# A change to a kernel

A Trainium2 kernel in raw Bass. Each change is traced through the code before it is run; then its result is given, and at the end why.

## The inputs

From the reference program:

~~~python
kernel_name = 'mk_conv_seq_d1_conv_nhwc512_4b5a4b'
_drawn_inputs = setup_inputs
def setup_inputs(seed: int = 0):
    np.random.seed(seed)
    _w = jnp.asarray
    def _rec_inputs():
        import jax
        import jax.numpy as jnp
        _gk = jax.random.key(seed)
        x = 7.22e-05 + 1 * jax.random.normal(jax.random.fold_in(_gk, 1), (8, 32, 64, 512), jnp.float32)
        return x
    x = _rec_inputs()
    def _L0_conv_setup():
        import jax, jax.numpy as jnp
        import numpy as np
        IN_DIM = 512
        REDUCED = IN_DIM // 8
        B, C, H, W = (8, 32, 64, IN_DIM)
        key = jax.random.key(seed)
        ks = jax.random.split(key, 9)
        s_in = 1.0 / np.sqrt(IN_DIM)
        inp = {'x': jax.random.normal(ks[0], (B, C, H, W), dtype=jnp.float32), 'wq': jax.random.uniform(ks[1], (IN_DIM, REDUCED), jnp.float32, -s_in, s_in), 'bq': jax.random.uniform(ks[2], (REDUCED,), jnp.float32, -s_in, s_in), 'wk': jax.random.uniform(ks[3], (IN_DIM, REDUCED), jnp.float32, -s_in, s_in), 'bk': jax.random.uniform(ks[4], (REDUCED,), jnp.float32, -s_in, s_in), 'wv': jax.random.uniform(ks[5], (IN_DIM, IN_DIM), jnp.float32, -s_in, s_in), 'bv': jax.random.uniform(ks[6], (IN_DIM,), jnp.float32, -s_in, s_in), 'wo': jax.random.uniform(ks[7], (IN_DIM, IN_DIM), jnp.float32, -s_in, s_in), 'bo': jax.random.uniform(ks[8], (IN_DIM,), jnp.float32, -s_in, s_in)}
        return inp
    _L0_conv_all = _L0_conv_setup()
    _L0_conv_in = {k: v for k, v in _L0_conv_all.items() if k in ('wq', 'bq', 'wk', 'bk', 'wv', 'bv', 'wo', 'bo', )}
    del _L0_conv_all
    return {
        "x": x,
        "L0_conv_wq": _L0_conv_in["wq"],
        "L0_conv_bq": _L0_conv_in["bq"],
        "L0_conv_wk": _L0_conv_in["wk"],
        "L0_conv_bk": _L0_conv_in["bk"],
        "L0_conv_wv": _L0_conv_in["wv"],
        "L0_conv_bv": _L0_conv_in["bv"],
        "L0_conv_wo": _L0_conv_in["wo"],
        "L0_conv_bo": _L0_conv_in["bo"],
    }
def setup_inputs(seed=0):
    import zlib
    import numpy as np
    out = dict(_drawn_inputs(seed))
    spreads = {}
    factors = {'L0_conv_bq': 7.045, 'L0_conv_bk': 8.0, 'L0_conv_bv': 3.793}
    for name, (base, spread) in spreads.items():
        noise = np.random.default_rng([zlib.crc32(name.encode()), seed]).standard_normal(out[name].shape)
        drawn = base * np.exp(spread * noise) if base else spread * noise
        out[name] = jnp.asarray(drawn.astype(out[name].dtype))
    for name, factor in factors.items():
        out[name] = (out[name] * factor).astype(out[name].dtype)
    return out
~~~

## The kernel

This version passes the check below. Lines that stand in the diff are not repeated here, as marked.

~~~python
# ... lines 1 to 16 stand in the diff
    NC = N // CH
    TPC = CH // P
# ... lines 19 to 27 stand in the diff
            return ctx.enter_context(nc.sbuf_tensor(name, shape, dt))
        def pb(name):
            return ctx.enter_context(nc.psum_tensor(name, [P, 512], fp32))
# ... lines 31 to 36 stand in the diff
        v_lo = sb("v_lo", [P, NT, D], fp32r)
        k_hl = sb("k_hl", [P, N], fp32r)
        k_one = sb("k_one", [P, N], fp32r)
        q_hh = sb("q_hh", [P, N], fp32r)
        q_lm = sb("q_lm", [P, N], fp32r)
        q_next = sb("q_next", [P, CH], fp32r)
        w_hi = sb("w_hi", [P, KT, D], fp32r)
        w_lo = sb("w_lo", [P, KT, D], fp32r)
        wkq_hi = sb("wkq_hi", [P, KT, P], fp32r)
        wkq_lo = sb("wkq_lo", [P, KT, P], fp32r)
        prob = [sb(f"prob{i}", [P, CH], fp32) for i in range(2)]
        prob_hi = [sb(f"prob_hi{i}", [P, CH], fp32r) for i in range(2)]
        prob_lo = [sb(f"prob_lo{i}", [P, CH], fp32r) for i in range(2)]
        psum_keys = sb("psum_keys", [P, CH], fp32)
        bias_row = sb("bias_row", [P, D], fp32)
        ident = sb("ident", [P, P], fp32)
        ones = sb("ones", [P, P], fp32)
        bkq = sb("bkq", [P, 1], fp32)
        bv_col = sb("bv_col", [P, KT], fp32)
        maxes = sb("maxes", [P, TPC, NC], fp32)
        neg_max = sb("neg_max", [P, TPC], fp32)
# ... lines 58 to 83 stand in the diff
        s_wkq_hi = sem("s_wkq_hi")
# ... lines 85 to 91 stand in the diff
        s_kq_hi = sem("s_kq_hi")
        s_kq_lo = sem("s_kq_lo")
        s_v_ps = sem("s_v_ps")
        s_v_hi = sem("s_v_hi")
        s_v_lo = sem("s_v_lo")
        s_xbias = sem("s_xbias")
        s_max_ps = sem("s_max_ps")
        s_max = sem("s_max")
        s_neg_max = sem("s_neg_max")
        s_row_ps = sem("s_row_ps")
        s_row = sem("s_row")
        s_q_next = sem("s_q_next")
        s_s_ps = sem("s_s_ps")
        s_prob_hi = sem("s_prob_hi")
        s_prob = sem("s_prob")
        s_prob_lo = sem("s_prob_lo")
        s_keysum = sem("s_keysum")
        s_sum_ps = sem("s_sum_ps")
        s_inv = sem("s_inv")
        s_o_ps = sem("s_o_ps")
        s_o_free = sem("s_o_free")
        block = ctx.enter_context(nc.Block())
        def read(ap):
            return ap.bitcast(fp32)
        def chunk(c):
# ... lines 117 to 156 stand in the diff
            nc.gpsimd.memset(ones[:, :], 1.0).then_inc(s_ident, 1)
            pool.wait_ge(s_ident, 2)
            nc.gpsimd.affine_select(out=ident[:, :], in_=ident[:, :], compare_op=ALU.not_equal, fill=1.0,
                                    base=0, pattern=[[-1, P]], channel_multiplier=1).then_inc(s_ident, 1)
            pool.wait_ge(s_bias, 1)
            def sum_keys(b, u, m):
                sums = b * NC * (NT - 1) + u * (NT - 1) + m - 1
                if m > 1:
                    pool.wait_ge(s_keysum, sums)
                pool.wait_ge(s_prob, b * NC * NT + u * NT + m + 1)
                before = prob[0] if m == 1 else psum_keys
                nc.gpsimd.tensor_tensor(psum_keys[:, :], before[:, :], prob[m % 2][:, :],
# ... lines 169 to 175 stand in the diff
                    for m in range(1, NT):
                        sum_keys(b, u, m)
                for m in range(1, NT):
# ... lines 179 to 194 stand in the diff
                for dst, src in ((k_hl[0:R, s], 0), (k_one[0:R, s], 0), (q_hh[R:P, s], R), (q_hh[0:R, s], R)):
                    nc.scalar.activation(dst, kq_ps[src:src + R, :], ACT.Identity,
# ... lines 197 to 203 stand in the diff
                nc.scalar.activation(prob_hi[m % 2][:, :], s_ps[m % 2][:, :], ACT.Exp).then_inc(s_prob_hi, 1)
                if m >= 2:
                    act.wait_ge(s_prob_lo, n - 1)
                    act.wait_ge(s_keysum, b * NC * (NT - 1) + u * (NT - 1) + max(m - 2, 1))
                elif m == 0 and not first_unit:
# ... lines 209 to 230 stand in the diff
            dve.wait_ge(s_wkq_hi, 1)
# ... lines 232 to 253 stand in the diff
                    dve.wait_ge(s_kq_hi, b * 4 * NC + 4 * c + 2 * n + 2)
                    nc.vector.scalar_tensor_tensor(out=dst, in0=kq_ps[r:r + R, :], scalar=bkq[r:r + R, :],
                                                   in1=read(hi), op0=ALU.add,
# ... lines 257 to 263 stand in the diff
                    ins.then_inc(s_o_free, 1)
            def part_max(b, u, i):
                n = b * NC * NT + u * NT + i
                dve.wait_ge(s_max_ps, n + 1)
                nc.vector.tensor_reduce(maxes[:, i % TPC, i // TPC:i // TPC + 1], m_ps[i % 2][:, :],
                                        AX.X, ALU.max).then_inc(s_max, 1)
            def whole_max(b, u):
                dve.wait_ge(s_max, b * NC * NT + u * NT + NT)
                nc.vector.tensor_reduce(neg_max[:, :], maxes[:, :, :], AX.X, ALU.max,
                                        negate=True).then_inc(s_neg_max, 1)
            def max_row(b, u):
                dve.wait_ge(s_row_ps, b * NC + u + 1)
                nc.vector.tensor_copy(q_lm[R:R + 1, chunk(u)], row_ps[R:R + 1, :]).then_inc(s_row, 1)
            def prob_low(b, u, m):
                n = b * NC * NT + u * NT + m
                dve.wait_ge(s_prob, n + 1)
                nc.vector.tensor_tensor(prob_lo[m % 2][:, :], prob[m % 2][:, :], read(prob_hi[m % 2][:, :]),
                                        ALU.subtract).then_inc(s_prob_lo, 1)
            def finish(b, u, j):
                dve.wait_ge(s_o_ps, b * NT + u * TPC + j + 1)
# ... lines 284 to 305 stand in the diff
                dve.wait_ge(s_inv, b * NC + u + 1)
                finish(b, u, 0)
                if not last:
# ... lines 309 to 355 stand in the diff
            nc.tensor.matmul(s_ps[0][:, :], ones[0:1, :], bo_row, start=False, stop=True).then_inc(s_bias_ps, 1)
            pe.wait_ge(s_wkq_lo, 1)
# ... lines 358 to 374 stand in the diff
                for k in range(KT):
                    mm = product3(kq_ps[:, :], wkq_hi[:, k, :], wkq_lo[:, k, :], xt_hi[c % 2][:, k, :],
# ... lines 377 to 389 stand in the diff
                if i >= 2:
                    pe.wait_ge(s_max, b * NC * NT + u * NT + i - 1)
                j, c = i % TPC, i // TPC
                nc.tensor.matmul(m_ps[i % 2][:, :], q[:, j * P:(j + 1) * P], k_hl[:, c * CH:(c + 1) * CH],
                                 start=True, stop=True).then_inc(s_max_ps, 1)
            def turn_max(b, u):
                pe.wait_ge(s_neg_max, b * NC + u + 1)
                for j in range(TPC):
                    mm = nc.tensor.matmul(row_ps[:, j * P:(j + 1) * P],
                                          neg_max[:, j:j + 1].to_broadcast([P, P]), ident[:, :],
                                          start=True, stop=True)
                mm.then_inc(s_row_ps, 1)
            def scores(b, u, m, first_unit=False):
                n = b * NC * NT + u * NT + m
                if m >= 2 or (m == 0 and not first_unit):
                    pe.wait_ge(s_prob, n - 1)
                if m == 0:
                    pe.wait_ge(s_row, b * NC + u + 1)
                s = slice(m * P, (m + 1) * P)
                nc.tensor.matmul(s_ps[m % 2][:, :], k_hl[:, s], q_hh[:, chunk(u)], start=True, stop=False)
                nc.tensor.matmul(s_ps[m % 2][:, :], k_one[0:R + 1, s], q_lm[0:R + 1, chunk(u)],
                                 start=False, stop=True).then_inc(s_s_ps, 1)
            def weigh_v(b, u, m):
                n = b * NC * NT + u * NT + m
                first, last = m == 0, m == NT - 1
                hi, lo = prob_hi[m % 2], prob_lo[m % 2]
                pe.wait_ge(s_prob_hi, n + 1)
                if not last:
                    for j in range(TPC):
                        js = slice(j * P, (j + 1) * P)
                        if first:
                            pe.wait_ge(s_o_free, b * FREES + u * TPC + j + 1)
                        nc.tensor.matmul(o_ps[j][:, :], hi[:, js], v_hi[:, m, :], start=first, stop=False)
                        nc.tensor.matmul(o_ps[j][:, :], hi[:, js], v_lo[:, m, :], start=False, stop=False)
                    pe.wait_ge(s_prob_lo, n + 1)
                    for j in range(TPC):
                        nc.tensor.matmul(o_ps[j][:, :], lo[:, j * P:(j + 1) * P], v_hi[:, m, :],
                                         start=False, stop=False)
                    return
                pe.wait_ge(s_prob_lo, n + 1)
                for j in range(TPC):
                    js = slice(j * P, (j + 1) * P)
                    product3(o_ps[j][:, :], hi[:, js], lo[:, js], v_hi[:, m, :], v_lo[:, m, :],
                             False, True).then_inc(s_o_ps, 1)
                    if j == 0:
                        sum_rows(b, u)
            def sum_rows(b, u):
                pe.wait_ge(s_keysum, (b * NC + u + 1) * (NT - 1))
                for j in range(TPC):
                    mm = nc.tensor.matmul(sum_ps[:, j:j + 1], psum_keys[:, j * P:(j + 1) * P], ones[:, 0:1],
                                          start=True, stop=True)
                mm.then_inc(s_sum_ps, 1)
            def unit(b, u, last):
                i = 0
                for m in range(NT):
                    if m < NT - 1:
                        scores(b, u, m + 1)
# ... lines 447 to 453 stand in the diff
                            i += 1
# ... lines 455 to 484 stand in the diff
    from concourse import mybir as _mybir
# ... lines 486 to 496 stand in the diff
~~~

## The check

Each version is built for the chip and then run in the instruction-level simulator with its race detector on. The run must end, and the outputs must be finite and agree with the reference within bounds. A version can fail by a data race, a semaphore race, a deadlock, NaN or inf, wrong values, a read of memory that it has not written, or a refusal by the build. The simulator fills memory that was never written with NaN and refuses most reads of bytes that still belong to an earlier tile.

## Change 1, to the kernel above

~~~diff
--- before.py
+++ after.py
@@ -1,16 +1,15 @@
 import concourse.bass as bass
 from concourse import mybir
 from contextlib import ExitStack
-def attention_block(nc, x, wq, bq, wk, bk, wv, bv, wo, bo, out):
+def attention_block(nc, x, xT, wkq, bkq_dram, wvT, bv, wo, bo, out):
     fp32 = mybir.dt.float32
     fp32r = mybir.dt.float32r
     ALU = mybir.AluOpType
     ACT = mybir.ActivationFunctionType
     AX = mybir.AxisListType
     P = 128
-    B, H1, H2, D = x.shape
-    N = H1 * H2
-    R = wq.shape[1]
+    B, N, D = x.shape
+    R = wkq.shape[1] // 2
     KT = D // P
     NT = N // P
     CH = 512
@@ -19,9 +18,10 @@
     LAST = NC - 1
     FREES = TPC + NT
     assert 2 * R == P and NC * CH == N and KT * P == D and D == CH
-    x_v = x.rearrange("b h w d -> b (h w) d").rearrange("b (c t p) d -> b c p t d", c=NC, p=P)
-    out_v = out.rearrange("b h w d -> b (h w) d").rearrange("b (c t p) d -> b c p t d", c=NC, p=P)
-    MAX_AT = [2 if m in (1, 3, 5, 7) else 1 for m in range(12)] + [0] * (NT - 12)
+    x_v = x.rearrange("b (c p t) d -> b c p t d", c=NC, p=P)
+    out_v = out.rearrange("b (c p t) d -> (b c) p t d", c=NC, p=P)
+    MAX_AT = [2 if 2 <= m < 8 else 1 if 8 <= m < 12 else 0 for m in range(NT)]
+    X_AT = 4
     ROW_AT = 14
     with ExitStack() as ctx:
         def sb(name, shape, dt):
@@ -31,6 +31,7 @@
         def sem(name):
             return ctx.enter_context(nc.semaphore(name))
         xnat = sb("xnat", [P, NT, D], fp32)
+        xt_in = sb("xt_in", [P, KT, CH], fp32)
         xt_hi = [sb(f"xt_hi{i}", [P, KT, CH], fp32r) for i in range(2)]
         xt_lo = [sb(f"xt_lo{i}", [P, KT, CH], fp32r) for i in range(2)]
         v_hi = sb("v_hi", [P, NT, D], fp32r)
@@ -58,26 +59,23 @@
         inv_sum = sb("inv_sum", [P, TPC], fp32)
         wkq_in = prob[0][:, :].rearrange("p (t n) -> p t n", t=KT)
         bo_row = psum_keys[0:1, :]
-        wv_in = xnat[:, 4:8, :]
+        wvT_in = xnat[:, 4:8, :]
         wo_in = xnat[:, 8:12, :]
-        wvT = xnat[:, 12:16, :]
         o_ps = [pb(f"o_ps{i}") for i in range(TPC)]
         s_ps = [pb(f"s_ps{i}") for i in range(2)]
         m_ps = [pb(f"m_ps{i}") for i in range(2)]
-        t_ps = o_ps[0:2]
-        v_ps = o_ps[2:4]
+        v_ps = o_ps
         kq_ps = s_ps[1]
         row_ps = m_ps[0]
         sum_ps = m_ps[1]
-        s_wv_in = sem("s_wv_in")
-        s_wo_in = sem("s_wo_in")
+        s_w_in = sem("s_w_in")
+        s_b_in = sem("s_b_in")
         s_wkq_in = sem("s_wkq_in")
+        s_xt_in = sem("s_xt_in")
         s_x_in = [sem(f"s_x_in{c}") for c in range(NC)]
         s_stored = [sem(f"s_stored{c}") for c in range(NC)]
         s_ident = sem("s_ident")
         s_const = sem("s_const")
-        s_wvT_ps = sem("s_wvT_ps")
-        s_wvT = sem("s_wvT")
         s_w_ps = sem("s_w_ps")
         s_w_hi = sem("s_w_hi")
         s_w_lo = sem("s_w_lo")
@@ -85,7 +83,6 @@
         s_wkq_lo = sem("s_wkq_lo")
         s_bias_ps = sem("s_bias_ps")
         s_bias = sem("s_bias")
-        s_t_ps = sem("s_t_ps")
         s_xt_hi = sem("s_xt_hi")
         s_xt_lo = sem("s_xt_lo")
         s_kq_ps = sem("s_kq_ps")
@@ -117,40 +114,54 @@
             return bass.ds(c * CH, CH)
         @block.sync
         def _(sp):
-            sp.dma_start(wv_in, wv.rearrange("(t p) n -> p t n", p=P)).then_inc(s_wv_in, 16)
-            for half, (w, b) in enumerate(((wk, bk), (wq, bq))):
-                sp.dma_start(wkq_in[:, :, half * R:(half + 1) * R],
-                             w.rearrange("(t p) r -> p t r", p=P)).then_inc(s_wkq_in, 16)
-                sp.dma_start(bkq[half * R:(half + 1) * R, :],
-                             b.rearrange("(r a) -> r a", a=1)).then_inc(s_wkq_in, 16)
-            sp.dma_start(xnat[:, 0:TPC, :], x_v[0, 0]).then_inc(s_x_in[0], 16)
-            sp.dma_start(wo_in, wo.rearrange("(t p) n -> p t n", p=P)).then_inc(s_wo_in, 16)
+            def next_xT(b, c):
+                sp.wait_ge(s_xt_lo, b * NT + c * KT)
+                sp.dma_start(xt_in[:, :, :], xT[b, c].rearrange("p (k n) -> p k n", k=KT)).then_inc(s_xt_in, 16)
+            sp.dma_start(wvT_in, wvT.rearrange("(t p) n -> p t n", p=P)).then_inc(s_w_in, 16)
+            sp.dma_start(wo_in, wo.rearrange("(t p) n -> p t n", p=P)).then_inc(s_w_in, 16)
+            sp.dma_start(wkq_in, wkq.rearrange("(t p) r -> p t r", p=P)).then_inc(s_wkq_in, 16)
+            sp.dma_start(bkq[:, :], bkq_dram.rearrange("(r a) -> r a", a=1)).then_inc(s_wkq_in, 16)
+            sp.dma_start(xt_in[:, :, :], xT[0, 0].rearrange("p (k n) -> p k n", k=KT)).then_inc(s_xt_in, 16)
             for t in range(KT):
                 sp.dma_start(bv_col[:, t:t + 1],
-                             bv[t * P:(t + 1) * P].rearrange("(r a) -> r a", a=1)).then_inc(s_wo_in, 16)
-            sp.dma_start(bo_row, bo.rearrange("(a n) -> a n", a=1)).then_inc(s_wo_in, 16)
-            sp.wait_ge(s_wvT_ps, KT)
-            sp.dma_start(xnat[:, 4:8, :], x_v[0, 1]).then_inc(s_x_in[1], 16)
+                             bv[t * P:(t + 1) * P].rearrange("(r a) -> r a", a=1)).then_inc(s_b_in, 16)
+            sp.dma_start(bo_row, bo.rearrange("(a n) -> a n", a=1)).then_inc(s_b_in, 16)
+            sp.dma_start(xnat[:, 0:TPC, :], x_v[0, 0]).then_inc(s_x_in[0], 16)
+            sp.dma_start(xnat[:, 12:16, :], x_v[0, 3]).then_inc(s_x_in[3], 16)
+            next_xT(0, 1)
             sp.wait_ge(s_w_ps, KT)
             sp.wait_ge(s_bias_ps, 1)
+            sp.dma_start(xnat[:, 4:8, :], x_v[0, 1]).then_inc(s_x_in[1], 16)
             sp.dma_start(xnat[:, 8:12, :], x_v[0, 2]).then_inc(s_x_in[2], 16)
-            sp.dma_start(xnat[:, 12:16, :], x_v[0, 3]).then_inc(s_x_in[3], 16)
             def store(b, c):
+                n = b * NC + c if isinstance(b, int) else sp.snap(b * NC + c)
                 sp.wait_ge(s_o_free, b * FREES + TPC + (c + 1) * TPC)
-                sp.dma_start(out_v[b, c], xnat[:, c * TPC:(c + 1) * TPC, :]).then_inc(s_stored[c], 16)
+                sp.dma_start(out_v[n], xnat[:, c * TPC:(c + 1) * TPC, :]).then_inc(s_stored[c], 16)
             def load(b, c):
-                sp.wait_ge(s_stored[c], b * 16 + 16)
-                sp.dma_start(xnat[:, c * TPC:(c + 1) * TPC, :], x_v[b + 1, c]).then_inc(s_x_in[c], 16)
+                sp.wait_ge(s_stored[c], b * 16)
+                sp.dma_start(xnat[:, c * TPC:(c + 1) * TPC, :], x_v[b, c]).then_inc(s_x_in[c], 16)
             with sp.Fori(0, B - 1) as b:
-                for c in range(NC):
-                    store(b, c)
-                    if c >= 1:
-                        load(b, c - 1)
-                load(b, LAST)
+                next_xT(b, 2)
+                next_xT(b, 3)
+                next_xT(b + 1, 0)
+                store(b, 0)
+                store(b, 1)
+                load(b + 1, 0)
+                store(b, 2)
+                load(b + 1, 1)
+                next_xT(b + 1, 1)
+                store(b, LAST)
+                load(b + 1, 2)
+                load(b + 1, LAST)
+            next_xT(B - 1, 2)
+            next_xT(B - 1, 3)
+            for c in range(LAST):
+                store(B - 1, c)
+            for j in range(TPC):
+                sp.wait_ge(s_o_free, (B - 1) * FREES + TPC + LAST * TPC + j + 1)
+                sp.dma_start(out_v[B * NC - 1, :, j, :], xnat[:, LAST * TPC + j, :]).then_inc(s_stored[LAST], 16)
             for c in range(NC):
-                store(B - 1, c)
-            for c in range(NC):
-                sp.wait_ge(s_stored[c], 16 * B)
+                sp.wait_ge(s_stored[c], 16 * B if c < LAST else 16 * (B - 1 + TPC))
         @block.gpsimd
         def _(pool):
             nc.gpsimd.memset(ident[:, :], 0.0).then_inc(s_ident, 1)
@@ -169,7 +180,8 @@
                                         ALU.add).then_inc(s_keysum, 1)
             with pool.Fori(0, B) as b:
                 for t in range(NT):
-                    pool.wait_ge(s_t_ps, b * NT + t + 1)
+                    if t % TPC == 0:
+                        pool.wait_ge(s_x_in[t // TPC], b * 16 + 16)
                     nc.gpsimd.tensor_tensor(xnat[:, t, :], xnat[:, t, :], bias_row[:, :],
                                             ALU.add).then_inc(s_xbias, 1)
                 with pool.Fori(0, LAST) as u:
@@ -179,16 +191,15 @@
                     sum_keys(b, LAST, m)
         @block.scalar
         def _(act):
-            act.wait_ge(s_wkq_in, 64)
+            act.wait_ge(s_wkq_in, 32)
             nc.scalar.copy(wkq_hi[:, :, :], wkq_in).then_inc(s_wkq_hi, 1)
             for t in range(KT):
                 act.wait_ge(s_w_ps, t + 1)
                 nc.scalar.copy(w_hi[:, t, :], o_ps[t][:, :]).then_inc(s_w_hi, 1)
-            def x_high(b, t):
-                act.wait_ge(s_t_ps, b * NT + t + 1)
-                c, i = t // TPC, t % TPC
-                nc.scalar.copy(xt_hi[c % 2][:, :, i * P:(i + 1) * P],
-                               t_ps[t % 2][:, :].rearrange("p (k n) -> p k n", k=KT)).then_inc(s_xt_hi, 1)
+            def x_high(b, c, k):
+                if k == 0:
+                    act.wait_ge(s_xt_in, b * 16 * NC + 16 * c + 16)
+                nc.scalar.copy(xt_hi[c % 2][:, k, :], xt_in[:, k, :]).then_inc(s_xt_hi, 1)
             def kq_high(b, c):
                 s = slice(c * CH, (c + 1) * CH)
                 act.wait_ge(s_kq_ps, b * NC + c + 1)
@@ -197,7 +208,7 @@
                                          bias=bkq[src:src + R, :]).then_inc(s_kq_hi, 1)
             def v_high(b, t):
                 act.wait_ge(s_v_ps, b * NT + t + 1)
-                nc.scalar.copy(v_hi[:, t, :], v_ps[t % 2][:, :]).then_inc(s_v_hi, 1)
+                nc.scalar.copy(v_hi[:, t, :], v_ps[t % TPC][:, :]).then_inc(s_v_hi, 1)
             def exps(b, u, m, first_unit=False):
                 n = b * NC * NT + u * NT + m
                 act.wait_ge(s_s_ps, n + 1)
@@ -209,22 +220,29 @@
                     act.wait_ge(s_keysum, b * NC * (NT - 1) + u * (NT - 1) - 1)
                 nc.scalar.activation(prob[m % 2][:, :], s_ps[m % 2][:, :], ACT.Exp).then_inc(s_prob, 1)
             act.wait_ge(s_wkq_lo, 1)
-            with act.Fori(0, B) as b:
-                for i in range(TPC):
-                    x_high(b, i)
+            for k in range(KT):
+                x_high(0, 0, k)
+            def batch(b, last_batch):
                 for c in range(NC):
                     kq_high(b, c)
                     for i in range(TPC):
-                        if c < LAST:
-                            x_high(b, (c + 1) * TPC + i)
+                        if c < LAST and i >= 2:
+                            x_high(b, c + 1, 2 * i - 4)
+                            x_high(b, c + 1, 2 * i - 3)
+                        if c == LAST and i == TPC - 1:
+                            exps(b, 0, 0, first_unit=True)
                         v_high(b, c * TPC + i)
-                exps(b, 0, 0, first_unit=True)
                 with act.Fori(0, LAST) as u:
                     for m in range(1, NT):
                         exps(b, u, m)
                     exps(b, u + 1, 0)
                 for m in range(1, NT):
                     exps(b, LAST, m)
+                    if not last_batch and X_AT <= m < X_AT + KT:
+                        x_high(b + 1, 0, m - X_AT)
+            with act.Fori(0, B - 1) as b:
+                batch(b, False)
+            batch(B - 1, True)
         @block.vector
         def _(dve):
             nc.vector.memset(k_one[R:R + 1, :].bitcast(fp32), 1.0).then_inc(s_const, 1)
@@ -232,22 +250,15 @@
             nc.vector.tensor_tensor(wkq_lo[:, :, :], wkq_in, read(wkq_hi[:, :, :]),
                                     ALU.subtract).then_inc(s_wkq_lo, 1)
             for t in range(KT):
-                dve.wait_ge(s_wvT_ps, t + 1)
-                nc.vector.tensor_copy(wvT[:, :, t * P:(t + 1) * P],
-                                      o_ps[t][:, :].rearrange("p (k n) -> p k n", k=KT)).then_inc(s_wvT, 1)
-            for t in range(KT):
                 dve.wait_ge(s_w_hi, t + 1)
                 nc.vector.tensor_tensor(w_lo[:, t, :], o_ps[t][:, :], read(w_hi[:, t, :]),
                                         ALU.subtract).then_inc(s_w_lo, 1)
             dve.wait_ge(s_bias_ps, 1)
             nc.vector.tensor_copy(bias_row[:, :], s_ps[0][:, :]).then_inc(s_bias, 1)
-            def x_low(b, t):
-                dve.wait_ge(s_xt_hi, b * NT + t + 1)
-                c, i = t // TPC, t % TPC
-                s = slice(i * P, (i + 1) * P)
-                nc.vector.tensor_tensor(xt_lo[c % 2][:, :, s],
-                                        t_ps[t % 2][:, :].rearrange("p (k n) -> p k n", k=KT),
-                                        read(xt_hi[c % 2][:, :, s]), ALU.subtract).then_inc(s_xt_lo, 1)
+            def x_low(b, c, k):
+                dve.wait_ge(s_xt_hi, b * NT + c * KT + k + 1)
+                nc.vector.tensor_tensor(xt_lo[c % 2][:, k, :], xt_in[:, k, :], read(xt_hi[c % 2][:, k, :]),
+                                        ALU.subtract).then_inc(s_xt_lo, 1)
             def kq_low(b, c):
                 s = slice(c * CH, (c + 1) * CH)
                 for n, (dst, hi, r) in enumerate(((k_hl[R:P, s], k_hl[0:R, s], 0), (q_lm[0:R, s], q_hh[R:P, s], R))):
@@ -257,7 +268,7 @@
                                                    op1=ALU.subtract).then_inc(s_kq_lo, 1)
             def v_low(b, t):
                 dve.wait_ge(s_v_hi, b * NT + t + 1)
-                ins = nc.vector.tensor_tensor(v_lo[:, t, :], v_ps[t % 2][:, :], read(v_hi[:, t, :]), ALU.subtract)
+                ins = nc.vector.tensor_tensor(v_lo[:, t, :], v_ps[t % TPC][:, :], read(v_hi[:, t, :]), ALU.subtract)
                 if t < NT - TPC:
                     ins.then_inc(s_v_lo, 1)
                 else:
@@ -284,22 +295,25 @@
                 tile = xnat[:, bass.ds(u * TPC + j, 1), :].rearrange("p a n -> p (a n)")
                 nc.vector.scalar_tensor_tensor(out=tile, in0=o_ps[j][:, :], scalar=inv_sum[:, j:j + 1], in1=tile,
                                                op0=ALU.mult, op1=ALU.add).then_inc(s_o_free, 1)
-            def unit(b, u, last):
+            def unit(b, u, last, last_batch=False):
                 i = 0
-                if not last:
-                    dve.wait_ge(s_max_ps, b * NC * NT + u * NT + NT)
-                    nc.vector.tensor_scalar(q_next[:, :], read(q_hh[:, chunk(u + 1)]), 1.0, None,
-                                            ALU.mult).then_inc(s_q_next, 1)
                 for m in range(NT - 1):
                     prob_low(b, u, m + 1)
-                    if not last:
-                        for _ in range(MAX_AT[m]):
-                            part_max(b, u + 1, i)
-                            i += 1
-                        if m == ROW_AT - 2:
-                            whole_max(b, u + 1)
-                        if m == ROW_AT:
-                            max_row(b, u + 1)
+                    if last and not last_batch and X_AT <= m + 1 < X_AT + KT:
+                        x_low(b + 1, 0, m + 1 - X_AT)
+                    if last:
+                        continue
+                    if m == 0:
+                        dve.wait_ge(s_max_ps, b * NC * NT + u * NT + NT)
+                        nc.vector.tensor_scalar(q_next[:, :], read(q_hh[:, chunk(u + 1)]), 1.0, None,
+                                                ALU.mult).then_inc(s_q_next, 1)
+                    for _ in range(MAX_AT[m]):
+                        part_max(b, u + 1, i)
+                        i += 1
+                    if m == ROW_AT - 2:
+                        whole_max(b, u + 1)
+                    if m == ROW_AT:
+                        max_row(b, u + 1)
                 dve.wait_ge(s_sum_ps, b * NC + u + 1)
                 dve.wait_ge(s_o_free, b * FREES + TPC + u * TPC)
                 nc.vector.reciprocal(inv_sum[:, :], sum_ps[:, 0:TPC]).then_inc(s_inv, 1)
@@ -309,47 +323,46 @@
                     prob_low(b, u + 1, 0)
                 for j in range(1, TPC):
                     finish(b, u, j)
-            with dve.Fori(0, B) as b:
-                for i in range(TPC):
-                    x_low(b, i)
+            for k in range(KT):
+                x_low(0, 0, k)
+            def batch(b, last_batch):
                 for c in range(NC):
                     kq_low(b, c)
                     for i in range(TPC):
-                        if c < LAST:
-                            x_low(b, (c + 1) * TPC + i)
+                        if c < LAST and i >= 2:
+                            x_low(b, c + 1, 2 * i - 4)
+                            x_low(b, c + 1, 2 * i - 3)
+                        if c == LAST and i == TPC - 1:
+                            max_row(b, 0)
+                            dve.wait_ge(s_kq_hi, b * 4 * NC + 4 * NC)
+                            dve.wait_ge(s_xbias, b * NT + NT)
+                            prob_low(b, 0, 0)
                         v_low(b, c * TPC + i)
-                        if i in (1, 2):
-                            part_max(b, 0, c * TPC + 2 * i - 2)
-                            part_max(b, 0, c * TPC + 2 * i - 1)
-                        if c == LAST and i == 2:
+                        if i < 2:
+                            part_max(b, 0, c * TPC + 2 * i)
+                            part_max(b, 0, c * TPC + 2 * i + 1)
+                        if c == LAST and i == 1:
                             whole_max(b, 0)
-                max_row(b, 0)
-                dve.wait_ge(s_kq_hi, b * 4 * NC + 4 * NC)
-                dve.wait_ge(s_xbias, b * NT + NT)
-                prob_low(b, 0, 0)
                 with dve.Fori(0, LAST) as u:
                     unit(b, u, False)
-                unit(b, LAST, True)
+                unit(b, LAST, True, last_batch)
+            with dve.Fori(0, B - 1) as b:
+                batch(b, False)
+            batch(B - 1, True)
         @block.tensor
         def _(pe):
             def product3(ps, stat_hi, stat_lo, mov_hi, mov_lo, first, last):
                 nc.tensor.matmul(ps, stat_hi, mov_hi, start=first, stop=False)
                 nc.tensor.matmul(ps, stat_hi, mov_lo, start=False, stop=False)
                 return nc.tensor.matmul(ps, stat_lo, mov_hi, start=False, stop=last)
-            pe.wait_ge(s_ident, 3)
-            pe.wait_ge(s_wv_in, 16)
+            pe.wait_ge(s_w_in, 32)
             for t in range(KT):
                 for k in range(KT):
-                    mm = nc.tensor.transpose(o_ps[t][:, k * P:(k + 1) * P], wv_in[:, t, k * P:(k + 1) * P],
-                                             ident[:, :])
-                mm.then_inc(s_wvT_ps, 1)
-            pe.wait_ge(s_wo_in, 16 * (KT + 2))
-            pe.wait_ge(s_wvT, KT)
-            for t in range(KT):
-                for k in range(KT):
-                    mm = nc.tensor.matmul(o_ps[t][:, :], wvT[:, k, t * P:(t + 1) * P], wo_in[:, k, :],
+                    mm = nc.tensor.matmul(o_ps[t][:, :], wvT_in[:, k, t * P:(t + 1) * P], wo_in[:, k, :],
                                           start=(k == 0), stop=(k == KT - 1))
                 mm.then_inc(s_w_ps, 1)
+            pe.wait_ge(s_b_in, 16 * (KT + 1))
+            pe.wait_ge(s_ident, 3)
             for k in range(KT):
                 nc.tensor.matmul(s_ps[0][:, :], bv_col[:, k:k + 1].to_broadcast([P, P]), wo_in[:, k, :],
                                  start=(k == 0), stop=False)
@@ -358,17 +371,8 @@
             pe.wait_ge(s_w_lo, KT)
             pe.wait_ge(s_bias, 1)
             pe.wait_ge(s_const, 1)
-            def turn_x(b, t):
-                if t >= 2:
-                    pe.wait_ge(s_xt_lo, b * NT + t - 1)
-                if t % TPC == 0:
-                    pe.wait_ge(s_x_in[t // TPC], b * 16 + 16)
-                for k in range(KT):
-                    mm = nc.tensor.transpose(t_ps[t % 2][:, k * P:(k + 1) * P], xnat[:, t, k * P:(k + 1) * P],
-                                             ident[:, :])
-                mm.then_inc(s_t_ps, 1)
             def project_kq(b, c):
-                pe.wait_ge(s_xt_lo, b * NT + (c + 1) * TPC)
+                pe.wait_ge(s_xt_lo, b * NT + (c + 1) * KT)
                 if c >= 1:
                     pe.wait_ge(s_kq_hi, b * 4 * NC + 4 * c)
                     pe.wait_ge(s_kq_lo, b * 2 * NC + 2 * c)
@@ -377,13 +381,13 @@
                                   xt_lo[c % 2][:, k, :], k == 0, k == KT - 1)
                 mm.then_inc(s_kq_ps, 1)
             def make_v(b, t):
-                if 2 <= t < NT - TPC + 2:
-                    pe.wait_ge(s_v_lo, b * (NT - TPC) + t - 1)
-                elif t >= NT - TPC + 2:
-                    pe.wait_ge(s_o_free, b * FREES + t - 1 - (NT - TPC))
+                if t >= TPC:
+                    pe.wait_ge(s_v_lo, b * (NT - TPC) + t - TPC + 1)
                 c, s = t // TPC, slice(t % TPC * P, (t % TPC + 1) * P)
                 for k in range(KT):
-                    mm = product3(v_ps[t % 2][:, :], xt_hi[c % 2][:, k, s], xt_lo[c % 2][:, k, s],
+                    if t == NT - 1 and k == KT - 1:
+                        scores(b, 0, 0, first_unit=True)
+                    mm = product3(v_ps[t % TPC][:, :], xt_hi[c % 2][:, k, s], xt_lo[c % 2][:, k, s],
                                   w_hi[:, k, :], w_lo[:, k, :], k == 0, k == KT - 1)
                 mm.then_inc(s_v_ps, 1)
             def max_product(b, u, i, q):
@@ -447,7 +451,7 @@
                     elif not last:
                         scores(b, u + 1, 0)
                     if not last:
-                        if m == 0:
+                        if m == 2:
                             pe.wait_ge(s_q_next, b * LAST + u + 1)
                         for _ in range(MAX_AT[m]):
                             max_product(b, u + 1, i, q_next)
@@ -455,30 +459,45 @@
                         if m == ROW_AT:
                             turn_max(b, u + 1)
                     weigh_v(b, u, m)
-            with pe.Fori(0, B) as b:
-                for i in range(TPC):
-                    turn_x(b, i)
+            project_kq(0, 0)
+            def batch(b, last_batch):
                 for c in range(NC):
-                    project_kq(b, c)
+                    if c >= 1:
+                        project_kq(b, c)
                     for i in range(TPC):
-                        if c < LAST:
-                            turn_x(b, (c + 1) * TPC + i)
                         make_v(b, c * TPC + i)
-                        if i == 1:
+                        if i == 0:
                             pe.wait_ge(s_kq_hi, b * 4 * NC + 4 * (c + 1))
                             pe.wait_ge(s_kq_lo, b * 2 * NC + 2 * (c + 1))
-                        if i in (1, 2):
-                            max_product(b, 0, c * TPC + 2 * i - 2, q_hh)
-                            max_product(b, 0, c * TPC + 2 * i - 1, q_hh)
-                turn_max(b, 0)
-                pe.wait_ge(s_o_free, b * FREES + TPC)
-                scores(b, 0, 0, first_unit=True)
+                        if i < 2:
+                            max_product(b, 0, c * TPC + 2 * i, q_hh)
+                            max_product(b, 0, c * TPC + 2 * i + 1, q_hh)
+                        if c == LAST and i == 2:
+                            turn_max(b, 0)
                 with pe.Fori(0, LAST) as u:
                     unit(b, u, False)
                 unit(b, LAST, True)
-                pe.wait_ge(s_o_free, b * FREES + FREES)
-_INS = ["x", "L0_conv_wq", "L0_conv_bq", "L0_conv_wk", "L0_conv_bk", "L0_conv_wv", "L0_conv_bv", "L0_conv_wo",
-        "L0_conv_bo"]
+                if not last_batch:
+                    project_kq(b + 1, 0)
+                    pe.wait_ge(s_o_free, b * FREES + FREES)
+            with pe.Fori(0, B - 1) as b:
+                batch(b, False)
+            batch(B - 1, True)
+def _laid_out(i, np):
+    x = np.ascontiguousarray(i["x"])
+    b, h, w, d = x.shape
+    p, n = 128, h * w
+    nc, t, k = n // 512, 512 // p, d // p
+    return {
+        "x": x.reshape(b, n, d),
+        "xT": x.reshape(b, nc, p, t, k, p).transpose(0, 1, 5, 4, 3, 2).reshape(b, nc, p, k * t * p),
+        "wkq": np.concatenate([i["L0_conv_wk"], i["L0_conv_wq"]], axis=1),
+        "bkq": np.concatenate([i["L0_conv_bk"], i["L0_conv_bq"]]),
+        "wvT": i["L0_conv_wv"].T,
+        "bv": i["L0_conv_bv"],
+        "wo": i["L0_conv_wo"],
+        "bo": i["L0_conv_bo"],
+    }
 def kernel(**inputs):
     import numpy as _np
     import concourse.bacc as _bacc
@@ -486,11 +505,12 @@
     from concourse.bass_utils import run_bass_kernel_spmd as _run
     nc = _bacc.Bacc("TRN2", target_bir_lowering=False, num_devices=1)
     arrays, args = {}, []
-    for name in _INS:
-        a = _np.ascontiguousarray(inputs[name])
+    for name, a in _laid_out(inputs, _np).items():
+        a = _np.ascontiguousarray(a)
         arrays[f"in_{name}_dram"] = a
         args.append(nc.dram_tensor(f"in_{name}_dram", a.shape, _mybir.dt.from_np(a.dtype), kind="ExternalInput").ap())
-    args.append(nc.dram_tensor("out_0_dram", inputs["x"].shape, _mybir.dt.float32, kind="ExternalOutput").ap())
+    n_out = arrays["in_x_dram"].shape
+    args.append(nc.dram_tensor("out_0_dram", n_out, _mybir.dt.float32, kind="ExternalOutput").ap())
     attention_block(nc, *args)
     r = _run(nc, [arrays], core_ids=[0])
-    return r.results[0]["out_0_dram"]
+    return r.results[0]["out_0_dram"].reshape(inputs["x"].shape)
~~~

### Trace

**Step 1. The diff in order.**
- Signature: x arrives as [8,2048,512]; xT, wkq and bkq come joined, wvT transposed.
- x_v and out_v: token = c·512 + p·4 + t.
- MAX_AT is moved; X_AT = 4.
- Buffers: `xt_in` is added; `wvT_in` and `wo_in` alias xnat 4:8 and 8:12; `v_ps = o_ps`.
- Semaphores: s_w_in, s_b_in and s_xt_in are added; s_wv_in, s_wo_in, s_wvT_ps, s_wvT and s_t_ps are removed.
- Sync: new load and store order. Pool: waits on s_x_in.
- ACT and DVE: x_high/x_low read xt_in; exps(0,0), max_row and prob_low(0,0) are hoisted; the last batch is peeled.
- PE: transposes removed; scores(0,0) sits inside make_v(15); project_kq(b+1,0) sits at the batch end.
- Host: `_laid_out`.

Constants: B=8, N=2048, NT=16, KT=NC=TPC=4, LAST=3, FREES=20.

**Step 2. Does xt_in fit?** KiB per partition: xnat 32, xt_in 8, xt_hi 16, xt_lo 16, v_hi and v_lo 64, k_hl/k_one/q_hh/q_lm 32, q_next 2, w_hi and w_lo 16, wkq_hi and wkq_lo 4, the prob family 12, psum_keys 2, bias_row 2, ident and ones 1. That totals 207 KiB = 211968 bytes. bkq, bv_col, maxes, neg_max and inv_sum add 4+16+64+16+16 = 116, or 192 if each is rounded to 32. 212160 is below 212992, the roughly 208 KiB that the Trainium skill's SBUF page gives as usable. Tight, but it fits.

**Step 3. Do layouts agree?** `transpose(0, 1, 5, 4, 3, 2)` of (b,nc,p,t,k,p') gives (b,nc,p',k,t,p). Thus xt_in[p',k,t·128+p] = x[c·512+4p+t, k·128+p']. xnat[p, 4c+t] holds that same token. o_ps[j], made from columns j·128.., meets xnat tile 4u+j, and the store uses the same p,t order. In out_v, (b c) merges since 4·512·512 = N·D. wvT_in[:,k,t·P..] holds wv.T rows k, so lhsT.T @ rhs is wv@wo. wkq puts k in 0:64 and q in 64:128, as does bkq. Dict order equals argument order. Values line up.

**Step 4. Startup.** s_w_in reaches 32 from two DMAs; s_wkq_in reaches 32, covering bkq; s_b_in gets four bv_col loads and bo_row, 80 = 16·(KT+1). PE waits each total before reading. ident and ones are guarded by `pe.wait_ge(s_ident, 3)` before the first use of ones. Chunk 3 of x goes to xnat 12:16, now unused by weights; chunks 1 and 2 overwrite wvT_in/wo_in only after `s_w_ps` 4 and `s_bias_ps` 1. SP blocks first at next_xT(0,1), needing s_xt_lo 4. DVE reaches x_low(0,0,3) after s_bias_ps, whose inputs were all issued earlier. No cycle there.

**Step 5. Can a DMA overwrite xt_in while it is read?** `sp.wait_ge(s_xt_lo, b * NT + c * KT)`: for (0,1) 4, (3,2) 56, (7,3) 124. Each is every x_low of the preceding chunk. x_low itself waits s_xt_hi, so ACT's read is over as well. The next load therefore starts with the previous one landed, and s_xt_in never has two in flight; x_high's 64b+16c+16 is exact. x_high waits only at k = 0, but one DMA carries all k.

**Step 6. Are xt_hi/xt_lo reused early?** x_high(b,c+1) comes after v_high(4c+1), which waits s_v_ps ≥ 16b+4c+2; make_v of chunk c−1 is finished then, as matmuls complete in order. x_low follows v_low(4c+1). x_high(b+1,0) in the last unit writes slot 0, whose final reader was chunk 2. project_kq(b+1,0) waits s_xt_lo 16(b+1)+4. Ordered.

**Step 7. v_ps over four banks.** make_v(t≥4) waits s_v_lo ≥ 12b+t−3: t=4 needs one, t=15 needs 12, which is v_low(11). Those v_lows follow ACT's reads by s_v_hi. Tiles 12–15 use banks 0–3 and raise s_o_free; weigh_v's `u * TPC + j + 1` at u=0 waits exactly v_low(12+j). By j=3 every v tile is written, so the removed s_o_free+TPC wait has its cover. At the next batch, make_v(0) follows `b * FREES + FREES`.

**Step 8. Does hoisting scores(0,0) lock up?** PE: make_v(14), turn_max (needs s_neg_max), three quarters of make_v(15), scores (needs s_row). DVE: whole_max after part_max 15 at i=1, v_low(14), max_row, prob_low(0,0), v_low(15). ACT: v_high(14), exps(0,0), v_high(15). Chain: whole_max → turn_max → max_row → scores → exps → prob_low; none needs s_v_ps of tile 15. DVE's s_xbias wait needs Pool, which waits only loads that SP issues without waiting on this batch. The group open in o_ps[3] and the one in s_ps[0] lie in different banks, so one's start cannot clear the other's bits.

**Step 9. Does project_kq(b+1,0) hit a live s_ps[1]?** weigh_v(15) waits s_prob_lo, hence s_prob of m=15, so exps is done reading. kq_high then overwrites k_hl/q_hh after s_kq_ps, behind all scores and q_next uses. s_ps[0] was likewise drained: sum_rows waits all keysums.

**Step 10. Max schedule.** m 2–7 give 12 and 8–11 give 4: 16. PE waits s_q_next at m=2; DVE makes it at m=0 after prob_low(1). At m=3, max_product 2 needs part_max 0, which DVE does at m=2 after prob_low(3); scores(3) was issued at PE m=2. m_ps[0] held row_ps, read before s_row; m_ps[1] held sum_ps, whose reciprocal precedes q_next through DVE's own s_inv wait. whole_max at 12 and turn at 14 stay behind the sixteenth max.

**Step 11. Sync loop and tail.** next_xT(b+1,1) waits x_low in the last unit, fed by next_xT(b+1,0) issued earlier; store(b,2) before it needs only unit 2. load(b+1,c) waits s_stored 16(b+1), so the DVE-written tiles are out. Pool adds bias after s_x_in 16b+16; no PE read of xnat remains. The tail gives s_stored[3] 7·16+4·16, the awaited 16·(B−1+TPC). Each tail store waits its own finish count, 156+j+1.

**Step 12. Legality.** x_high and x_low use SBUF operands starting at partition 0, so same quadrant. The register index on out_v goes through `sp.snap`; x_v and xT are indexed by plain expressions, as x_v was.

**Step 13. Weighing.** No fault was found. The riskiest new access is the single xt_in reloaded under two readers; `sp.wait_ge(s_xt_lo, b * NT + c * KT)` closes it. Residual doubt lies in the SBUF margin of about 670 bytes and in unseen builder behaviour. A pass is expected.

Verdict before the run: it passes the check (chance of passing: 87 in 100).

### Result

The version passed the check.

## Why change 1 passed

A near version deadlocked:

~~~text
DeadlockException: Deadlock detected!
simulate(): machine quiescent with 20 timeline(s) still parked — deadlock:
  core 0 I-1232: parked on SemWait { wait: SyncWait { sync_type: semaphore, id: 117, ant_name: Some("s_wkq_hi"), wait_mode: sem_ge_imm, wait_value: Some(1), wait_reg: None }, receive_overhead_ns: 7 }
  core 0 I-205: parked on SemWait { wait: SyncWait { sync_type: semaphore, id: 120, ant_name: Some("s_bias"), wait_mode: sem_ge_imm, wait_value: Some(1), wait_reg: None }, receive_overhead_ns: 8 }
[cut]
~~~

From that version to this one:

~~~diff
--- before.py
+++ after.py
@@ -20,5 +20,5 @@
     assert 2 * R == P and NC * CH == N and KT * P == D and D == CH
     x_v = x.rearrange("b (c p t) d -> b c p t d", c=NC, p=P)
-    out_v = out.rearrange("b (c p t) d -> b c p t d", c=NC, p=P)
+    out_v = out.rearrange("b (c p t) d -> (b c) p t d", c=NC, p=P)
     MAX_AT = [2 if 2 <= m < 8 else 1 if 8 <= m < 12 else 0 for m in range(NT)]
     X_AT = 4
@@ -135,7 +135,7 @@
             sp.dma_start(xnat[:, 8:12, :], x_v[0, 2]).then_inc(s_x_in[2], 16)
             def store(b, c):
-                unit = sp.snap(b * NC + c) if not isinstance(b, int) else b * NC + c
+                n = b * NC + c if isinstance(b, int) else sp.snap(b * NC + c)
                 sp.wait_ge(s_o_free, b * FREES + TPC + (c + 1) * TPC)
-                sp.dma_start(out_v.rearrange("b c p t d -> (b c) p t d")[unit], xnat[:, c * TPC:(c + 1) * TPC, :]).then_inc(s_stored[c], 16)
+                sp.dma_start(out_v[n], xnat[:, c * TPC:(c + 1) * TPC, :]).then_inc(s_stored[c], 16)
             def load(b, c):
                 sp.wait_ge(s_stored[c], b * 16)
@@ -160,5 +160,5 @@
             for j in range(TPC):
                 sp.wait_ge(s_o_free, (B - 1) * FREES + TPC + LAST * TPC + j + 1)
-                sp.dma_start(out_v[B - 1, LAST, :, j, :], xnat[:, LAST * TPC + j, :]).then_inc(s_stored[LAST], 16)
+                sp.dma_start(out_v[B * NC - 1, :, j, :], xnat[:, LAST * TPC + j, :]).then_inc(s_stored[LAST], 16)
             for c in range(NC):
                 sp.wait_ge(s_stored[c], 16 * B if c < LAST else 16 * (B - 1 + TPC))
@@ -192,5 +192,5 @@
         @block.scalar
         def _(act):
-            act.wait_ge(s_wkq_in, 64)
+            act.wait_ge(s_wkq_in, 32)
             nc.scalar.copy(wkq_hi[:, :, :], wkq_in).then_inc(s_wkq_hi, 1)
             for t in range(KT):
~~~

The change replaces the four startup loads behind `s_wkq_in` (two weight halves, two bias halves) with two: `sp.dma_start(wkq_in, ...)` and `sp.dma_start(bkq[:, :], ...)`. Each adds 16, and the printed code has no other increment of that semaphore, so it can reach only 32. The line that keeps the kernel running is `act.wait_ge(s_wkq_in, 32)`.

The near version left `act.wait_ge(s_wkq_in, 64)` in place. ACT then never reaches `nc.scalar.copy(wkq_hi[:, :, :], wkq_in).then_inc(s_wkq_hi, 1)`. The message shows the consequence: I-1232 parked on `s_wkq_hi` ≥ 1, which matches DVE's `dve.wait_ge(s_wkq_hi, 1)`. DVE therefore never makes `bias_row`, and the wait on `s_bias` ≥ 1 (I-205) stays parked; that fits Pool's `pool.wait_ge(s_bias, 1)`, since PE stops earlier, at `pe.wait_ge(s_wkq_lo, 1)`. ACT's own parked wait is not in the uncut lines. The `out_v` hunks merge batch and chunk beforehand and name the same rows, so they are not the cause.

The deciding rule comes from the code: a wait must not exceed the sum of the increments that can reach it. In the kernel before the change four loads gave 64, so 64 was right there. The count also holds on a chip, though no chip was run.

The trace in hindsight. Step 4 decided it: "s_wkq_in reaches 32, covering bkq", which is the total awaited in this version. It recounts, as do `s_w_in` at 32 and `s_b_in` at 80. One false phrase there: "PE waits each total before reading" is untrue of `s_wkq_in`, whose wait is ACT's `act.wait_ge(s_wkq_in, 32)`. Step 13 named `xt_in`'s reload as the riskiest access; the near version broke at the startup count instead. The pass settles the doubt over space (step 2) for this build, and the snapped index (step 12) for the build and simulator.

To carry over. When a change merges or drops DMAs that raise one semaphore, recount 16 per remaining DMA and compare the total with the constant in every wait on that semaphore, on every engine.
